# A change to a kernel

A Trainium2 kernel in raw Bass. Each change is traced through the code before it is run; then its result is given, and at the end why.

## The inputs

From the reference program:

~~~python
kernel_name = 'mk_perceiver_d2_seqx_r4_ae4c87'
~~~

The reference program's inputs, by name, type and shape:

~~~text
x: float32 [32, 64, 256]
ctx_1024: float32 [32, 256, 256]
mask_1x1xSxS2_ik1: int32 [1, 1, 64, 256]
L0_xattn_ln1_g: float32 [256]
L0_xattn_ln1_b: float32 [256]
L0_xattn_ln2_g: float32 [256]
L0_xattn_ln2_b: float32 [256]
L0_xattn_Wq: float32 [256, 1024]
L0_xattn_Wkv: float32 [256, 2048]
L0_xattn_Wo: float32 [1024, 256]
L0_attn_Wq: float32 [256, 256]
L0_attn_bq: float32 [256]
L0_attn_Wk: float32 [256, 256]
L0_attn_bk: float32 [256]
L0_attn_Wv: float32 [256, 256]
L0_attn_bv: float32 [256]
L0_attn_gamma: float32 [256]
L0_attn_beta: float32 [256]
L0_ffn_w_gate: int32 [768, 256]
L0_ffn_w_up: int32 [768, 256]
L0_ffn_w_down: int32 [256, 768]
L1_xattn_Wq: float32 [256, 256]
L1_xattn_bq: float32 [256]
L1_xattn_Wk: float32 [256, 256]
L1_xattn_bk: float32 [256]
L1_xattn_Wv: float32 [256, 256]
L1_xattn_bv: float32 [256]
L1_xattn_Wo: float32 [256, 256]
L1_xattn_bo: float32 [256]
L1_attn_ln_w: float32 [256]
L1_attn_ln_b: float32 [256]
L1_attn_Wi: float32 [64, 256]
L1_attn_bi: float32 [64]
L1_attn_Wf: float32 [64, 256]
L1_attn_bf: float32 [64]
L1_attn_Wz: float32 [64, 256]
L1_attn_bz: float32 [64]
L1_attn_Wo: float32 [64, 256]
L1_attn_bo: float32 [64]
L1_attn_Wp: float32 [256, 64]
L1_attn_bp: float32 [256]
L1_ffn_Wr: float32 [256, 8]
L1_ffn_br: float32 [8]
L1_ffn_W1: float32 [8, 256, 1024]
L1_ffn_b1: float32 [8, 1024]
L1_ffn_W2: float32 [8, 1024, 256]
L1_ffn_b2: float32 [8, 256]
~~~

## The kernel

This version passes the check below. Parts that the changes do not touch are left out, as marked.

~~~python
from contextlib import ExitStack
import concourse.bass as bass
from concourse import mybir
F32 = mybir.dt.float32
F32R = mybir.dt.float32r
I32 = mybir.dt.int32
ALU = mybir.AluOpType
ACT = mybir.ActivationFunctionType
AX = mybir.AxisListType
P = 128
D = 256
KD = D // P
B = 32
S = 64
S2 = 256
T = B * S
NT = T // P
# ... lines 18 to 27 left out
class Tools:
    def __init__(self, nc, ctx, stage):
        self.nc, self.ctx, self.stage = nc, ctx, stage
    def sb(self, name, shape, dt=F32):
        return self.ctx.enter_context(self.nc.sbuf_tensor(f"{self.stage}_{name}", shape, dt))
# ... lines 33 to 44 left out
    mm = None
# ... lines 46 to 50 left out
class TileStats:
# ... lines 52 to 68 left out
    def close(self, dve, c):
# ... lines 70 to 73 left out
        dve.tensor_tensor(tmp[:, 0, :], raw[:, :, 1], raw[:, :, 4], ALU.add).then_inc(self.stats, 1)
        dve.tensor_tensor(tmp[:, 1, :], raw[:, :, 1], raw[:, :, 4], ALU.subtract).then_inc(self.stats, 1)
        dve.tensor_tensor(tmp[:, 2, :], raw[:, :, 2], raw[:, :, 5], ALU.add).then_inc(self.stats, 1)
# ... lines 77 to 79 left out
        dve.tensor_scalar(tmp[:, 4, :], tmp[:, 2, :], self.gain / D, self.bias, ALU.mult, ALU.add).then_inc(self.stats, 1)
        dve.wait_ge(self.stats, base + 6)
        dve.scalar_tensor_tensor(out=self.vareps[:, at], in0=tmp[:, 3, :], scalar=0.25 * self.gain, in1=tmp[:, 4, :],
                                 op0=ALU.mult, op1=ALU.add).then_inc(self.stats, 1)
# ... lines 84 to 120 left out
class RightSide:
    def __init__(self, nc, ctx):
        self.nc, self.ctx = nc, ctx
    def sb(self, name, shape, dt=F32):
        return self.ctx.enter_context(self.nc.sbuf_tensor(f"right_{name}", shape, dt, side="right"))
def linear_feed(nc, k, x_sb, banks, w):
# ... lines 127 to 129 left out
    with ExitStack() as ctx:
# ... lines 131 to 191 left out
        def _(pool):
# ... lines 193 to 203 left out
            def add_beta(c):
                pool.wait_ge(l_xn, PER * (c + 1))
                at = slice(c * PER, (c + 1) * PER)
                pool.tensor_tensor(x_sb[:, at, :], x_sb[:, at, :], beta[:, :].unsqueeze(1).to_broadcast([P, PER, D]),
                                   ALU.add).then_inc(x_beta, 1)
# ... lines 209 to 234 left out
        def _(pe):
# ... lines 236 to 260 left out
            def states(t):
# ... lines 262 to 269 left out
                for b in range(2):
                    for m in range(KD):
                        mm = pe.matmul(st_bank[b][:, m * (P + 1):(m + 1) * (P + 1)],
                                       kk[b * S:(b + 1) * S, t % 2, m * P:(m + 1) * P],
                                       vext[b * S:(b + 1) * S, t % 2, m, :], start=True, stop=True)
                mm.then_inc(state_psum, 1)
            def contexts(t):
# ... lines 277 to 279 left out
                for b in range(2):
                    for m in range(KD):
                        at = t % PER * P + b * S
                        mm = pe.matmul(ctx_bank[b * S:(b + 1) * S, m * (P + 8):(m + 1) * (P + 8)],
                                       qt[:, t // PER % 2, m, at:at + S], kvm[:, t % 2, b, m, :], start=True, stop=True)
# ... lines 285 to 352 left out
        def _(act):
            def rows_apply(c):
                if c == Ahead.CHUNKS:
                    act.wait_ge(l_shift, 1)
                for i in range(PER):
                    t = PER * c + i
                    act.activation(xn[:, c % 2, i, :], x_sb[:, t, :], ACT.Identity, bias=shift_l[:, t:t + 1],
# ... lines 360 to 376 left out
            def ffn_apply(c):
                act.wait_ge(f_shift, c + 1)
                act.wait_ge(x_lin, PER * (c + 1))
                for i in range(PER):
                    t = PER * c + i
                    act.activation(fn[:, i, :], x_sb[:, t, :], ACT.Identity, bias=shift_f[:, t:t + 1],
# ... lines 383 to 430 left out
        def _(dve):
            def keys_values(t):
# ... lines 433 to 436 left out
                dve.tensor_tensor(kpre[:, t % 2, :], kv_bank[:, 0:D], bkv[:, 0:D], ALU.add).then_inc(k_pre, 1)
                dve.tensor_tensor(vext[:, t % 2, :, 0:P],
                                  kv_bank[:, D:2 * D].rearrange("p (m n) -> p m n", m=KD),
                                  bkv[:, D:2 * D].rearrange("p (m n) -> p m n", m=KD), ALU.add).then_inc(v_ready, 1)
# ... lines 441 to 451 left out
            def contexts(t):
# ... lines 453 to 465 left out
                dve.tensor_tensor(y[:, t % PER, :], ctxn[:, t % 2, :], xn[:, t // PER % 2, t % PER, :],
                                  ALU.add).then_inc(y_ready, 1)
# ... lines 468 to 470 left out
            def scale_rows(c):
                dve.wait_ge(norm_y.rstd_ready, c + 1)
                dve.wait_ge(x_beta, c + 1)
                for i in range(PER + 2):
# ... lines 475 to 478 left out
                    if 1 <= i <= PER:
                        dve.wait_ge(scaled, t)
                        dve.scalar_tensor_tensor(out=x_sb[:, t - 1, :], in0=y[:, i - 1, :], scalar=norm_y.rstd[:, t - 1:t],
                                                 in1=x_sb[:, t - 1, :], op0=ALU.mult, op1=ALU.add).then_inc(x_lin, 1)
                    if i >= 2:
                        dve.wait_ge(x_lin, t - 1)
                        norm_f.row(dve, x_sb[:, t - 2, :], t - 2)
                norm_f.close(dve, c)
            def rows_stats(c):
                for i in range(PER):
                    norm_l.row(dve, x_sb[:, PER * c + i, :], PER * c + i)
# ... lines 490 to 503 left out
            def residual(c, i):
                n = PER * c + i
                dve.wait_ge(down_psum, n + 1)
                dve.tensor_tensor(x_sb[:, n, :], x_sb[:, n, :], down_bank[n % 2][:, 0:D], ALU.add).then_inc(x_done, 1)
            def near_rows(c):
                dve.wait_ge(x_done, PER * (c + 1))
                for i in range(PER):
                    near.norm.row(dve, x_sb[:, PER * c + i, :], PER * c + i)
# ... lines 512 to 584 left out
def decoder(nc, k, x_sb, banks, w, out):
    HD, R = 16, 4
# ... lines 587 to 594 left out
    HALF_B = B // 2
    with ExitStack() as ctx:
# ... lines 597 to 608 left out
        with ExitStack() as inner:
            q_bd = Tools(nc, inner, "q").sb("bd", [P, B, KD, 2, S])
# ... lines 611 to 629 left out
        with ExitStack() as inner:
# ... lines 631 to 633 left out
            wo = att.sb("wo", [P, KD, D])
# ... lines 635 to 639 left out
            vz = att.sb("vz", [P, 2, 2, KD, R, 2 * W32])
            ones = att.sb("ones", [P, 2 * W32])
            mark = att.sb("mark", [P, 4])
            sc = att.sb("sc", [P, KD, R, S2])
            low = att.sb("low", [P, KD, R])
            p = att.sb("p", [P, KD, R, S2])
            pt = att.sb("pt", [P, KD, R, 2, P])
            rden = att.sb("rden", [P, KD * S])
            ot = att.sb("ot", [P, 2, KD, P])
# ... lines 649 to 664 left out
            return (lo if a else hi)[par][:, 1].rearrange("p (f n) -> p f n", f=NF)
        loads, consts, pre = sem("loads"), sem("consts"), sem("pre")
        a_xn, a_psum, a_xt = sem("a_xn"), sem("a_psum"), sem("a_xt")
        q_psum, q_act, q_dve = sem("q_psum"), sem("q_act"), sem("q_dve")
        ctx_in, c_hi, c_lo = [sem("ctx_in0"), sem("ctx_in1")], sem("c_hi"), sem("c_lo")
        k_psum, k_done, v_psum, v_done = sem("k_psum"), sem("k_done"), sem("v_psum"), sem("v_done")
        s_psum, s_low, p_ready, pt_psum, pt_done = sem("s_psum"), sem("s_low"), sem("p_ready"), sem("pt_psum"), sem("pt_done")
        o_psum, o_rec, o_read, w_psum, x_att = sem("o_psum"), sem("o_rec"), sem("o_read"), sem("w_psum"), sem("x_att")
        x_bo = sem("x_bo")
        late_loads, side_psum, b_cols, wr_split = sem("late_loads"), sem("side_psum"), sem("b_cols"), sem("wr_split")
        r_const = sem("r_const")
        r_xn, r_xt, r_gate, r_zo, r_out = sem("r_xn"), sem("r_xt"), sem("r_gate"), sem("r_zo"), sem("r_out")
        r_step, r_pre, r_exp, r_cell, r_tanh, r_h, x_bp = (sem(n) for n in
                                                           ("r_step", "r_pre", "r_exp", "r_cell", "r_tanh", "r_h", "x_bp"))
        m_xn, m_hi, m_lo = sem("m_xn"), sem("m_hi"), sem("m_lo")
        w_in, e_hi, e_lo = [sem("w_in0"), sem("w_in1")], sem("e_hi"), sem("e_lo")
        e_high, router_psum, gates_ready, b2_in = sem("e_high"), sem("router_psum"), sem("gates_ready"), sem("b2_in")
        h_psum, h_hi, h_f, h_lo = sem("h_psum"), sem("h_hi"), sem("h_f"), sem("h_lo")
        y_psum, y_read, x_step, x_done, stored = sem("y_psum"), sem("y_read"), sem("x_step"), sem("x_done"), sem("stored")
        proj_bank, s_bank, pt_bank, o_bank = banks[0], banks[2:6], banks[6:8], banks[1]
        h_bank, y_bank, router_bank = banks[2:4], banks[4:8], banks[0]
        s_q = -1.0 / HD ** 0.5
        in_slot = {}
        for c in range(NCH):
            for kind, first in (("rt", 11), ("rg", 13), ("ro", 17), ("mt", 23)):
                for j in range(2):
                    if 8 * c + first + j < B:
                        in_slot[8 * c + first + j] = (kind, c, j)
        in_step = {0: ("mt", 1, 1), 2: ("ro", 2, 0), 3: ("ro", 2, 1), 6: ("rt", 3, 0), 7: ("rt", 3, 1), 8: ("rg", 3, 0),
                   9: ("rg", 3, 1), 11: ("mt", 2, 0), 12: ("mt", 2, 1), 15: ("ro", 3, 0), 16: ("ro", 3, 1), 20: ("mt", 3, 0),
# ... lines 695 to 700 stand in the diff
            return {"rt": (r_xt, 2 * c + j + 1), "rg": ((r_gate, r_zo)[j], 2 * c + 2), "ro": (r_out, 2 * c + j + 1),
                    "mt": (m_lo, 2 * c + j + 1)}[kind]
        block = ctx.enter_context(nc.Block())
        @block.sync
        def _(sp):
            keys = rows(w["ctx_turned"])
            def context(i):
                if i >= 3:
                    sp.wait_ge(c_lo, i - 2)
                sp.dma_start(ctx_raw[:, i % 2], keys[:, :, i * 2 * S2:(i + 1) * 2 * S2]).then_inc(ctx_in[i % 2], 16)
            sp.dma_start(wo[:, :, :], rows(w["L1_xattn_Wo"])).then_inc(loads, 16)
            for half in range(2):
                sp.dma_start(mask_i[half * S:(half + 1) * S, :], w["mask_1x1xSxS2_ik1"]).then_inc(loads, 16)
            for t in range(2):
                sp.dma_start(bv[:, t, :], everywhere(w["L1_xattn_bv"])).then_inc(loads, 16)
            sp.dma_start(bo[:, :], everywhere(w["L1_xattn_bo"])).then_inc(loads, 16)
            with nc.allow_non_contiguous_dma(reason="vectors as columns"):
                sp.dma_start(lnw[:, :], column(w["L1_attn_ln_w"])).then_inc(late_loads, 16)
                sp.dma_start(lnb[:, :], column(w["L1_attn_ln_b"])).then_inc(late_loads, 16)
                sp.dma_start(wr[:, :, :], rows(w["L1_ffn_Wr"])).then_inc(late_loads, 16)
                for g, n in enumerate("ifzo"):
                    for half in range(2):
                        sp.dma_start(gate_bias[half * N:(half + 1) * N, g:g + 1],
                                     w[f"L1_attn_b{n}"].rearrange("(p a) -> p a", a=1)).then_inc(late_loads, 16)
            for g, n in enumerate("ifzo"):
                sp.dma_start(wg[:, :, g, :], rows(w[f"L1_attn_W{n}"])).then_inc(late_loads, 16)
            for half in range(2):
                sp.dma_start(wp[half * N:(half + 1) * N, :], w["L1_attn_Wp"]).then_inc(late_loads, 16)
            sp.dma_start(bp[:, :], everywhere(w["L1_attn_bp"])).then_inc(late_loads, 16)
            sp.dma_start(br[:, :], everywhere(w["L1_ffn_br"])).then_inc(late_loads, 16)
            sp.dma_start(b1r[:, :], w["L1_ffn_b1"].rearrange("e (f p) -> (e f) p", p=P)).then_inc(late_loads, 16)
            def load_weights(e):
                par = e % 2
                if e == 1:
                    sp.wait_ge(s_psum, B)
# ... lines 736 to 750 left out
            for c in range(NCH):
                sp.wait_ge(x_done, 4 * c + 4)
                sp.dma_start(out.rearrange("(t p) d -> p t d", p=P)[:, 4 * c:4 * c + 4, :],
                             x_sb[:, 4 * c:4 * c + 4, :]).then_inc(stored, 16)
# ... lines 755 to 762 left out
        def _(pool):
# ... lines 764 to 778 left out
            def output_bias(t):
                pool.wait_ge(r_xn, t + 1)
                pool.tensor_tensor(x_sb[:, t, :], x_sb[:, t, :], bp[:, :], ALU.add).then_inc(x_bp, 1)
# ... lines 782 to 787 left out
            for b in range(B):
# ... lines 789 to 801 left out
                    norm_r.power(pool, 3)
                if 3 <= g < 7:
                    output_bias(12 + g - 3)
                if g == 7:
                    norm_m.power(pool, 2)
                if g == 17:
                    norm_m.power(pool, 3)
        @block.tensor
        def _(pe):
            def turn_rows(c):
                for i in range(4):
                    t = 4 * c + i
                    pe.wait_ge(a_xn, t + 1)
                    if t >= 4:
                        pe.wait_ge(a_xt, t - 3)
                    for kd in range(KD):
                        mm = pe.transpose(banks[4 + i][:, kd * P:(kd + 1) * P], xn_a(t)[:, kd * P:(kd + 1) * P], k.ident[:, :])
                    mm.then_inc(a_psum, 1)
            def queries(c):
                pe.wait_ge(a_xt, 4 * c + 4)
                for m in range(KD):
                    if c >= 1:
                        pe.wait_ge((q_act, q_dve)[m], c)
                    for kd in range(KD):
                        mm = pe.matmul(s_bank[m][:, :], wq[:, kd, m * P:(m + 1) * P], xt_a(c)[:, kd, :],
                                       start=kd == 0, stop=kd == KD - 1)
                    mm.then_inc(q_psum, 1)
            def keys_proj(b):
                i, half = b // 2, b % 2
                if i >= 1:
# ... lines 832 to 839 stand in the diff
                mm.then_inc(k_psum, 1)
            def values_proj(b):
                i, half = b // 2, b % 2
                pe.wait_ge(k_done, b + 1)
                for t in range(2):
                    at = half * S2 + t * P
                    mm = product3(pe, proj_bank[:, t * D:(t + 1) * D], lambda a, kd: ctx_t[:, i % 2, a, kd, at:at + P],
                                  lambda a, kd: wv[:, a, kd, :])
                mm.then_inc(v_psum, 1)
            def energies(b):
                pe.wait_ge(k_done, b + 1)
                if b >= 1:
                    pe.wait_ge(s_low, 8 * b)
                for m in range(KD):
                    for r in range(R):
                        rows_r = slice(r * W32, (r + 1) * W32)
                        mm = pe.matmul(s_bank[r][:, m * S2:(m + 1) * S2], q_bd[rows_r, b, m].rearrange("p h q -> p (h q)"),
                                       kt[rows_r, b % 2, m, :], start=True, stop=True)
                mm.then_inc(s_psum, 1)
            def turn(b, m):
                for half in range(2):
                    pe.wait_ge(p_ready, 8 * b + 4 * m + 2 * half + 2)
                    if 2 * b + m >= 1:
                        pe.wait_ge(pt_done, 2 * (2 * b + m) - 1 + half)
                    if m == 1 and half == 1 and b in in_slot:
                        pe.wait_ge(*read_out(*in_slot[b]))
                    for n in range(2):
                        for t in range(2):
                            mm = pe.transpose(pt_bank[half][:, (2 * n + t) * P:(2 * n + t + 1) * P],
                                              p[:, m, 2 * half + n, t * P:(t + 1) * P], k.ident[:, :])
                    mm.then_inc(pt_psum, 1)
            def weigh(b, m):
                pe.wait_ge(pt_done, 2 * (2 * b + m) + 2)
                if m == 0:
# ... lines 874 to 879 stand in the diff
                            of = ones[:, par * W32:(par + 1) * W32] if what else vz[:, b % 2, t, m, r, par * W32:(par + 1) * W32]
                            mm = pe.matmul(o_bank[r * W32:(r + 1) * W32, (2 * what + m) * S:(2 * what + m + 1) * S], of,
                                           pt[:, m, r, t, par * S:(par + 1) * S], start=n == 0, stop=n == 3)
                if m == 1:
# ... lines 884 to 892 stand in the diff
                side = side_of(kind, c, j)
                if n >= 1:
                    pe.wait_ge(*read_out(*side_order[n - 1]))
                if kind in ("rt", "mt"):
                    pe.wait_ge(r_xn if kind == "rt" else m_xn, 4 * c + 2 * j + 2)
                    for i in range(2):
                        for kd in range(KD):
                            mm = pe.transpose(side[:, (2 * kd + i) * P:(2 * kd + i + 1) * P],
                                              (xn_r if kind == "rt" else xn_m)[:, 2 * j + i, kd * P:(kd + 1) * P], k.ident[:, :])
                if kind == "rg":
                    pe.wait_ge(r_xt, 2 * c + 2)
                    for g in range(2):
                        for half in range(2):
                            for kd in range(KD):
                                mm = pe.matmul(side[half * N:(half + 1) * N, g * SEG:(g + 1) * SEG], wg[:, kd, 2 * j + g, :],
                                               xt_r[:, kd, half * SEG:(half + 1) * SEG], start=kd == 0, stop=kd == KD - 1)
                if kind == "ro":
                    pe.wait_ge(r_h, c + 1)
                    for i in range(2):
                        mm = pe.matmul(side[:, i * D:(i + 1) * D], d1[j * N:(j + 1) * N, i * P:(i + 1) * P],
                                       wp[j * N:(j + 1) * N, :], start=True, stop=True)
                mm.then_inc(side_psum, 1)
            def hidden(e, n):
                c, at = n // NF, n % NF
                if n == 0:
                    pe.wait_ge(e_lo, 4 if e == 0 else 2 + 2 * e + 1)
                if e == 0 and at == 0:
                    pe.wait_ge(m_lo, 2 * c + 2)
                step = STEPS * e + n
                if step >= 2:
# ... lines 923 to 944 left out
            def router(c):
                pe.wait_ge(wr_split, 2)
                if c == 0:
                    pe.wait_ge(x_att, NT)
                for t in range(4 * c, 4 * c + 4):
                    mm = product3(pe, router_bank[:, t * E:(t + 1) * E], lambda a, kd: xt[:, c, a, kd, t % 4 * P:(t % 4 + 1) * P],
                                  lambda a, kd: wrs[:, a, kd, :])
                mm.then_inc(router_psum, 1)
            keys_proj(0)
            turn_rows(0)
            turn_rows(1)
            queries(0)
            values_proj(0)
            turn_rows(2)
            queries(1)
            turn_rows(3)
            queries(2)
            queries(3)
            pe.wait_ge(late_loads, 16 * 20)
            pe.wait_ge(a_xt, NT)
            pe.transpose(banks[7][:, 0:E * NF], b1r[:, :], k.ident[0:E * NF, 0:E * NF]).then_inc(side_psum, 1)
            pe.wait_ge(q_act, NCH)
            pe.wait_ge(q_dve, NCH)
            pe.wait_ge(b_cols, 1)
            pe.wait_ge(loads, 96)
            for b in range(B):
                energies(b)
                if b >= 1:
                    turn(b - 1, 1)
# ... lines 974 to 979 stand in the diff
                    values_proj(b + 1)
# ... lines 981 to 991 stand in the diff
                hidden(e, n % STEPS)
                if n == 1:
                    project_output(NT - 1)
                output((n - 1) // STEPS, (n - 1) % STEPS)
                if n - 1 in in_step:
                    if n == 1:
                        pe.wait_ge(o_read, B)
                    side_step(*in_step[n - 1])
                if n in (17, 18, 19, 26):
                    router((17, 18, 19, 26).index(n))
            output(E - 1, STEPS - 1)
        @block.scalar
        def _(act):
            def rows_turned(c):
                for i in range(4):
                    act.wait_ge(a_psum, 4 * c + i + 1)
                    act.copy(xt_a(c)[:, :, i * P:(i + 1) * P],
                             banks[4 + i][:, 0:D].rearrange("p (k n) -> p k n", k=KD)).then_inc(a_xt, 1)
            def queries(c):
                act.wait_ge(q_psum, KD * c + 1)
                for par in range(2):
                    ins = act.activation(q_bd[:, 8 * c:8 * c + 8, 0, par, :],
                                         s_bank[0][:, :].rearrange("p (b q) -> p b q", q=S), ACT.Identity,
                                         bias=q_bias[:, par, 0:1], scale=q_scale[:, par:par + 1])
                ins.then_inc(q_act, 1)
            def keys_proj(b):
                act.wait_ge(k_psum, b + 1)
                for m in range(KD):
                    ins = act.activation(kt[:, b % 2, m, :], proj_bank[:, m * S2:(m + 1) * S2], ACT.Identity,
# ... lines 1021 to 1088 left out
            for b in range(B):
# ... lines 1090 to 1094 left out
                for r in range(1, R):
                    weights_of(b, 0, r)
                if b + 1 < B:
                    keys_proj(b + 1)
                turn(b, 0)
                for r in range(R):
# ... lines 1101 to 1109 left out
            turn(B - 1, 1)
# ... lines 1111 to 1124 left out
        def _(dve):
# ... lines 1126 to 1132 left out
            def rows_stats(c):
                for t in range(4 * c, 4 * c + 4):
                    norm_a.row(dve, x_sb[:, t, :], t)
                norm_a.close(dve, c)
            def rows_apply(c):
                if c == Near.CHUNKS:
                    dve.wait_ge(norm_a.rstd_ready, 1)
                for t in range(4 * c, 4 * c + 4):
                    norm_a.apply(dve, xn_a(t), x_sb[:, t, :], t).then_inc(a_xn, 1)
            def queries(c):
                dve.wait_ge(q_psum, KD * c + 2)
                for par in range(2):
                    ins = dve.tensor_scalar(q_bd[:, 8 * c:8 * c + 8, 1, par, :],
                                            s_bank[1][:, :].rearrange("p (b q) -> p b q", q=S), q_scale[:, par:par + 1],
                                            q_bias[:, par, 1:2], ALU.mult, ALU.add)
                ins.then_inc(q_dve, 1)
            def values_proj(b):
                dve.wait_ge(v_psum, b + 1)
                if b >= 2:
                    dve.wait_ge(o_psum, b - 1)
                to = vz[:, b % 2].rearrange("p t m r e -> p (t m r e)").rearrange("p (u e) -> p u e", e=2 * W32)
                src = proj_bank[:, :].rearrange("p (u h e) -> p u h e", h=2, e=HD)
                bias = bv[:, :, :].rearrange("p t (u h e) -> p (t u) h e", h=2, e=HD)
                for par in range(2):
                    at = par * (W32 + HD)
                    ins = dve.tensor_tensor(to[:, :, at:at + HD], src[:, :, par, :], bias[:, :, par, :], ALU.add)
                ins.then_inc(v_done, 1)
            def lowest(b, m, first, last):
                dve.wait_ge(s_psum, b + 1)
                if b >= 1:
                    dve.wait_ge(p_ready, 8 * (b - 1) + 4 * m + last)
                at = 2 * m + first // 2
                dve.memset(mark[:, at:at + 1], 0.0)
                for r in range(first, last):
                    dve.tensor_tensor_reduce(sc[:, m, r, :], s_bank[r][:, m * S2:(m + 1) * S2], mask[:, :], 1.0, 3e38, ALU.add,
                                             ALU.min, low[:, m, r:r + 1]).then_inc(s_low, 1)
            def normalise(b):
                dve.wait_ge(o_psum, b + 1)
                i, half = b // 2, b % 2
                if i >= 2:
                    dve.wait_ge(w_psum, i - 1)
                dve.reciprocal(rden[:, :], o_bank[:, KD * S:2 * KD * S]).then_inc(o_rec, 1)
                dve.wait_ge(o_rec, b + 1)
                dve.tensor_tensor(ot[:, i % 2, :, half * S:(half + 1) * S], o_bank[:, 0:KD * S].rearrange("p (m q) -> p m q", q=S),
                                  rden[:, :].rearrange("p (m q) -> p m q", q=S), ALU.mult).then_inc(o_read, 1)
            def add_bias(i):
                dve.tensor_tensor(x_sb[:, i, :], x_sb[:, i, :], bo[:, :], ALU.add).then_inc(x_bo, 1)
# ... lines 1180 to 1186 stand in the diff
            def cell_apply(c):
                dve.wait_ge(norm_r.rstd_ready, c + 1)
                if c >= 1:
                    dve.wait_ge(r_xt, 2 * c)
                for i in range(4):
                    norm_r.apply(dve, xn_r[:, i, :], x_sb[:, 4 * c + i, :], 4 * c + i).then_inc(r_xn, 1)
            def cell_rows_high(c):
                dve.wait_ge(r_gate, 2 * c + 2)
                s.give(dve.tensor_scalar(li, li, -20.0, None, ALU.max))
                s.give(dve.tensor_scalar(lf, lf, -20.0, None, ALU.max))
                dve.wait_ge(s.sem, s.n)
                s.give(dve.tensor_copy(d1, li))
                dve.wait_ge(s.sem, s.n)
            def cell_run(c):
                seg = lambda v: v.rearrange("p (g s) -> p g s", s=S)
                s.give(dve.tensor_tensor(seg(d1)[:, :, 0:1], seg(li)[:, :, 0:1], seg(lf)[:, :, 0:1], ALU.max))
                dve.wait_ge(s.sem, s.n)
                s.give(dve.memset(seg(lf)[:, :, 0:1], FORGET))
                dve.wait_ge(s.sem, s.n)
                s.give(dve.tensor_tensor_scan(m_run, lf, d1, 0.0, ALU.add, ALU.max))
                dve.wait_ge(s.sem, s.n)
            def cell_weights(c):
                seg = lambda v: v.rearrange("p (g s) -> p g s", s=S)
                dve.tensor_tensor(d1, li, m_run, ALU.subtract).then_inc(r_pre, 1)
                fs = f[:, :].rearrange("p (g s) -> p g s", s=S)
                s.give(dve.tensor_tensor(fs[:, :, 1:S], seg(lf)[:, :, 1:S], seg(m_run)[:, :, 0:S - 1], ALU.add))
                s.give(dve.memset(fs[:, :, 0:1], FORGET))
                dve.wait_ge(s.sem, s.n)
                dve.tensor_tensor(f[:, :], f[:, :], m_run, ALU.subtract).then_inc(r_pre, 1)
            def cell_scan(c):
# ... lines 1217 to 1220 left out
                dve.tensor_tensor_scan(lf, f[:, :], d1, 0.0, ALU.mult, ALU.add).then_inc(r_cell, 1)
            def cell_output(c):
                dve.wait_ge(r_tanh, c + 1)
                dve.wait_ge(r_zo, 2 * c + 2)
                dve.scalar_tensor_tensor(out=d1, in0=o[:, :], scalar=1.0, in1=li, op0=ALU.add, op1=ALU.mult).then_inc(r_h, 1)
            def side_read(kind, c, j):
                side = side_of(kind, c, j)
                if kind == "rg" and j == 0:
                    dve.wait_ge(side_psum, side_place[kind, c, j] + 2)
                    for g, to in enumerate((li, lf)):
                        dve.tensor_scalar(to, side[:, g * SEG:(g + 1) * SEG], gate_bias[:, g:g + 1], 20.0, ALU.add,
                                          ALU.min).then_inc(r_gate, 1)
                if kind == "ro":
# ... lines 1234 to 1236 left out
                    dve.tensor_tensor(x_sb[:, t:t + 2, :], x_sb[:, t:t + 2, :], side[:, :].rearrange("p (t d) -> p t d", t=2),
                                      ALU.add).then_inc(r_out, 1)
                    dve.wait_ge(r_out, 2 * c + j + 1)
                    for i in range(2):
                        norm_m.row(dve, x_sb[:, t + i, :], t + i)
# ... lines 1242 to 1246 left out
            def moe_apply(c):
# ... lines 1248 to 1250 left out
                for i in range(4):
                    norm_m.apply(dve, xn_m[:, i, :], x_sb[:, 4 * c + i, :], 4 * c + i).then_inc(m_xn, 1)
# ... lines 1253 to 1308 left out
            for par in range(2):
                s.give(dve.tensor_reduce(own[:, par:par + 1], k.head_mask[:, :].rearrange("p (r a) -> p r a", a=2)[:, :, par],
                                         AX.X, ALU.add))
            dve.wait_ge(s.sem, s.n)
            s.give(dve.tensor_scalar(q_scale[:, :], own[:, :], s_q, None, ALU.mult))
            dve.wait_ge(s.sem, s.n)
            for par in range(2):
                s.give(dve.tensor_scalar(q_bias[:, par, :], bq[:, :], q_scale[:, par:par + 1], None, ALU.mult))
            dve.wait_ge(s.sem, s.n)
            dve.engine_nop().then_inc(pre, 1)
            rows_apply(1)
            rows_apply(2)
            rows_stats(3)
            queries(0)
            rows_apply(3)
            dve.wait_ge(loads, 96)
            dve.wait_ge(consts, 4)
            values_proj(0)
            queries(1)
            s.give(dve.tensor_scalar(mask[:, :], mask_i, 0.0, MASKED, ALU.is_equal, ALU.mult))
            queries(2)
            queries(3)
            def late_constants():
                dve.wait_ge(late_loads, 16 * 20)
                dve.tensor_scalar(wp[:, :], wp[:, :], 0.5, None, ALU.mult).then_inc(r_const, 1)
                dve.tensor_scalar(o_bias[:, :], gate_bias[:, 3:4], 0.5, None, ALU.mult).then_inc(r_const, 1)
                dve.wait_ge(wr_split, 1)
                dve.tensor_tensor(wrs[:, 1], wr[:, :, :], wrs[:, 0].bitcast(F32), ALU.subtract).then_inc(wr_split, 1)
            for b in range(B):
                slot_head(b)
# ... lines 1339 to 1352 stand in the diff
                slot_late(b)
                if b == 2:
                    late_constants()
            each = lambda v: v[:, :].unsqueeze(2).to_broadcast([P, NT, E])
            def go(ins):
                s.give(ins)
                dve.wait_ge(s.sem, s.n)
            def entmax():
                dve.wait_ge(router_psum, NCH)
                go(dve.tensor_tensor(xs[:, :, :], router_bank[:, 0:NT * E].rearrange("p (t e) -> p t e", e=E),
                                     br[:, :].unsqueeze(1).to_broadcast([P, NT, E]), ALU.add))
                go(dve.tensor_scalar(xs[:, :, :], xs[:, :, :], 0.5, None, ALU.mult))
                go(dve.tensor_reduce(top[:, :], xs[:, :, :], AX.X, ALU.max))
                s.give(dve.tensor_scalar(tau[:, :], top[:, :], 1.0, None, ALU.subtract))
                go(dve.tensor_scalar(dm[:, :], top[:, :], (1.0 / E) ** 0.5, None, ALU.subtract))
                go(dve.tensor_tensor(dm[:, :], dm[:, :], tau[:, :], ALU.subtract))
                go(dve.tensor_tensor(dif[:, :, :], xs[:, :, :], each(tau), ALU.subtract))
                go(dve.scalar_tensor_tensor(out=sq[:, :, :], in0=dif[:, :, :], scalar=0.0, in1=dif[:, :, :],
                                            op0=ALU.max, op1=ALU.mult))
                go(dve.tensor_reduce(f_lo[:, :], sq[:, :, :], AX.X, ALU.add))
                go(dve.tensor_scalar(f_lo[:, :], f_lo[:, :], 1.0, None, ALU.subtract))
                for it in range(BISECTIONS):
                    step = 0.5 ** (it + 1)
                    if 8 <= it < 24:
                        split_piece(2, it - 8)
                    go(dve.scalar_tensor_tensor(out=tau_m[:, :], in0=dm[:, :], scalar=step, in1=tau[:, :],
                                                op0=ALU.mult, op1=ALU.add))
                    go(dve.tensor_tensor(dif[:, :, :], xs[:, :, :], each(tau_m), ALU.subtract))
                    go(dve.scalar_tensor_tensor(out=sq[:, :, :], in0=dif[:, :, :], scalar=0.0, in1=dif[:, :, :],
                                                op0=ALU.max, op1=ALU.mult))
                    go(dve.tensor_reduce(f_m[:, :], sq[:, :, :], AX.X, ALU.add))
# ... lines 1384 to 1387 left out
                    go(dve.scalar_tensor_tensor(out=tau[:, :], in0=inc[:, :], scalar=step, in1=tau[:, :],
                                                op0=ALU.mult, op1=ALU.add))
                go(dve.tensor_reduce(f_m[:, :], sq[:, :, :], AX.X, ALU.add))
# ... lines 1391 to 1394 left out
            def weigh(e, c, src, last=False, pieces=()):
                for i in range(4):
                    t = 4 * c + i
                    if i < len(pieces):
                        split_piece(e + 1, pieces[i])
                    dve.scalar_tensor_tensor(out=x_sb[:, t, :], in0=src(t), scalar=xs[:, t, e:e + 1], in1=x_sb[:, t, :],
                                             op0=ALU.mult, op1=ALU.add).then_inc(x_done if last else x_step, 1)
                if not last:
                    weigh.steps += 4
                    dve.wait_ge(x_step, weigh.steps)
            weigh.steps = 0
            bias_of = lambda e: lambda t: b2[:, e, :]
            def weigh_first(c):
                for e in range(2):
                    weigh(e, c, lambda t: (kept if e else acc)[:, t, :])
                    weigh(e, c, bias_of(e))
            def add_output(e, c, split_next):
                chunk = NCH * e + c
                own_pieces = range(6 * c, min(6 * c + 6, 16)) if split_next else ()
                weigh(e, c, bias_of(e), pieces=own_pieces[0:3])
                dve.wait_ge(y_psum, chunk + 1)
                last = e == E - 1
                weigh(e, c, lambda t: y_bank[c % 2 * 2 + t % 4 // 2][:, t % 2 * D:(t % 2 + 1) * D], last,
# ... lines 1418 to 1420 left out
            normalise(B - 1)
# ... lines 1422 to 1457 left out
class RowStats:
# ... lines 1459 to 1471 left out
    def finish(self, dve, base):
        raw, tmp, n = self.raw, self.tmp, self.n
        dve.wait_ge(self.stats, base + n)
        dve.tensor_tensor(tmp[:, 0, :], raw[:, :, 1], raw[:, :, 4], ALU.add).then_inc(self.stats, 1)
        dve.tensor_tensor(tmp[:, 1, :], raw[:, :, 1], raw[:, :, 4], ALU.subtract).then_inc(self.stats, 1)
        dve.tensor_tensor(tmp[:, 2, :], raw[:, :, 2], raw[:, :, 5], ALU.add).then_inc(self.stats, 1)
# ... lines 1478 to 1480 left out
        dve.tensor_scalar(tmp[:, 4, :], tmp[:, 2, :], self.gain / D, self.bias, ALU.mult, ALU.add).then_inc(self.stats, 1)
        dve.wait_ge(self.stats, base + n + 6)
        dve.scalar_tensor_tensor(out=self.vareps[:, :], in0=tmp[:, 3, :], scalar=0.25 * self.gain, in1=tmp[:, 4, :],
                                 op0=ALU.mult, op1=ALU.add).then_inc(self.stats, 1)
# ... lines 1485 to 1491 left out
def latent_attention(nc, k, x_sb, banks, w):
    INNER = 1024
    HD = 64
    NU = INNER // P
    LK = S2 + S
    ALL = 2 * LK
    COUPLES = NT // 2
    with ExitStack() as ctx:
# ... lines 1500 to 1508 left out
        wo = tools.sb("wo", [P, 2, NU, D], F32R)
# ... lines 1510 to 1529 left out
        w_in = [sem(n + "_in") for n in ("wq", "wk", "wv", "wo")]
        w_hi = [sem(n + "_hi") for n in ("wq", "wk", "wv", "wo")]
        w_lo = [sem(n + "_lo") for n in ("wq", "wk", "wv", "wo")]
# ... lines 1533 to 1538 left out
        v_psum, v_done, l_psum, l_done = sem("v_psum"), sem("v_done"), sem("l_psum"), sem("l_done")
# ... lines 1540 to 1542 left out
        proj_bank, s_bank, pt_bank, o_bank, g_bank = banks[0:2], banks[2:4], (banks[4], banks[7]), banks[5], banks[6]
        weights = ((wq, "L0_xattn_Wq", 0), (None, "L0_xattn_Wkv", 0), (wv, "L0_xattn_Wkv", INNER), (wo, "L0_xattn_Wo", None))
# ... lines 1545 to 1570 left out
        def bank_of(kind, c, off, a):
            return proj_bank[place[kind, 2 * c + off, a] % 2]
        def read_out(kind, i, a):
            if kind == "g":
                return g_lo, 2 * (NU * i + a) + 2
            if kind == "v":
                return v_done, 8 * i + (a + 1)
# ... lines 1578 to 1599 left out
        def _(sp):
# ... lines 1601 to 1627 left out
            sp.dma_start(x_sb[:, 0:2, :], rows_x[:, 0:2, :]).then_inc(x_in[0], 16)
# ... lines 1629 to 1635 left out
            sp.dma_start(x_sb[:, 2:NT, :], rows_x[:, 2:NT, :]).then_inc(x_in[1], 16)
# ... lines 1637 to 1707 left out
        def _(pe):
# ... lines 1709 to 1738 left out
            def keys_weight(n):
                if n == 0:
                    pe.wait_ge(w_in[1], 16)
                for hp in (2 * n, 2 * n + 1):
                    for kd in range(KD):
                        at_w = kd * INNER + hp * P
                        mm = pe.transpose((s_bank + [o_bank, g_bank])[n][:, (hp % 2 * KD + kd) * P:(hp % 2 * KD + kd + 1) * P],
# ... lines 1746 to 1759 left out
            def values(c, off, a):
# ... lines 1761 to 1764 left out
                for n in range(2):
                    at_col = b * (LK + S) + n * P
# ... lines 1767 to 1777 left out
            def project_output(c, off, _a):
# ... lines 1779 to 1783 left out
                for hp in range(NU):
                    for j, (x, y) in enumerate(PASSES):
                        mm = pe.matmul(dst[:, 0:D], at[:, x, hp, :], wo[:, y, hp, :], start=hp == 0 and j == 0,
# ... lines 1787 to 1805 left out
            def weigh(c, off, hp):
                i = 2 * c + off
                if hp % 2 == 0:
                    pe.wait_ge(v_done, 8 * i + hp + 2)
                if hp % 4 == 0:
                    pe.wait_ge(l_done, 2 * i + hp // 4 + 1)
                wait(pe, o_lo, NU * i + hp)
                pe.wait_ge(pt_done, 16 * i + 2 * hp + 2)
                for b in range(2):
                    for t in range(3):
                        for h in range(2):
                            col = hp % 2 * P + h * HD
                            at_v, at_p = hp * P + h * HD, (2 if t == 2 else 3 * b + t) * P + h * S
                            of = v_l[:, b, at_v:at_v + HD] if t == 2 else v[:, hp // 2 % 2, 2 * b + t, col:col + HD]
                            mm = pe.matmul(o_bank[h * HD:(h + 1) * HD, b * S:(b + 1) * S], of, pt[:, at_p:at_p + S],
                                           start=t == 0, stop=t == 2)
                mm.then_inc(o_psum, 1)
            do = {"m": latents_turned, "t": context_turned, "q": queries, "g": query_keys, "v": values,
                  "l": latent_values, "w": project_output}
            def slot(c, off, s, first, last):
# ... lines 1826 to 1837 left out
                if begun:
                    weigh(c, *after(off, s, 1))
# ... lines 1840 to 1855 left out
            weigh(COUPLES - 1, 1, NU - 1)
            project_output(COUPLES - 1, 1, 0)
        @block.scalar
        def _(act):
# ... lines 1860 to 1878 left out
            def values(c, off, a):
                act.wait_ge(v_psum, 8 * (2 * c + off) + a + 1)
                vp, b = a // 2, a % 2
                act.copy(v[:, vp % 2, 2 * b:2 * b + 2, :].rearrange("p t n -> p (t n)"),
                         bank_of("v", c, off, a)[:, :]).then_inc(v_done, 1)
            def latent_values(c, off, a):
                act.wait_ge(l_psum, 2 * (2 * c + off) + a + 1)
                for b in range(2):
                    own = slice(b * S, (b + 1) * S)
                    ins = act.copy(v_l[own, b, a * 512:(a + 1) * 512], bank_of("l", c, off, a)[own, :])
                ins.then_inc(l_done, 1)
            def keys_weight(n):
                act.wait_ge(wk_psum, n + 1)
                act.copy(wk_t[:, 2 * n:2 * n + 2, :].rearrange("p u n -> p (u n)"), (s_bank + [o_bank, g_bank])[n][:, :]).then_inc(wk_done, 1)
            def query_keys(c, off, hp):
# ... lines 1894 to 1896 left out
                for h, bank in enumerate((g_bank, bank_of("g", c, off, hp))):
                    act.copy(qk[:, hp % 2, 0, :, :, h * S:(h + 1) * S],
# ... lines 1899 to 1908 left out
            def output(c, off, hp):
                act.wait_ge(o_psum, NU * (2 * c + off) + hp + 1)
                act.copy(at[:, 0, hp, :], o_bank[:, 0:P]).then_inc(o_hi, 1)
# ... lines 1912 to 1956 left out
        def _(dve):
# ... lines 1958 to 1993 left out
            def query_keys(c, off, hp):
                n = NU * (2 * c + off) + hp
                for h, bank in enumerate((g_bank, bank_of("g", c, off, hp))):
                    dve.wait_ge(g_hi, 2 * n + h + 1)
                    cols = lambda x: qk[:, hp % 2, x, :, :, h * S:(h + 1) * S]
# ... lines 1999 to 2004 left out
            def normalise(c, off, hp, h):
                u = 2 * hp + h
                now = 16 * (2 * c + off) + u + 1
                dve.wait_ge(p_exp, now)
                dve.reciprocal(rinv[:, u:u + 1], rsum[:, u:u + 1]).then_inc(p_inv, 1)
                dve.wait_ge(p_inv, now)
                cols = p[:, hp % 2, h * LK:(h + 1) * LK]
                dve.tensor_scalar(cols, cols, rinv[:, u:u + 1], None, ALU.mult).then_inc(p_ready, 1)
            def output(c, off, hp):
                dve.wait_ge(o_hi, NU * (2 * c + off) + hp + 1)
                dve.tensor_tensor(at[:, 1, hp, :], o_bank[:, 0:P], at[:, 0, hp, :].bitcast(F32),
                                  ALU.subtract).then_inc(o_lo, 1)
            def residual(c, off):
                i = 2 * c + off
                dve.wait_ge(w_psum, i + 1)
                dve.tensor_tensor(x_sb[:, i, :], x_sb[:, i, :], bank_of("w", c, off, 0)[:, 0:D], ALU.add).then_inc(x_done, 1)
            def latents_apply(t):
                norm_x.apply(dve, xl[:, t, :], x_sb[:, t, :], t - 2).then_inc(xl_ready, 1)
            def slot(c, off, s, first, last):
# ... lines 2024 to 2030 left out
                normalise(c, off, s, 0)
                normalise(c, off, s, 1)
                if first and off == 0:
# ... lines 2034 to 2036 left out
                    for t in range(2 * s + 2, min(2 * s + 4, NT)):
                        norm_x.row(dve, x_sb[:, t, :], t - 2)
# ... lines 2039 to 2047 left out
                if s == 4 and 1 <= i <= 4 * Ahead.CHUNKS:
                    dve.wait_ge(x_done, i)
                    k.ahead.norm.row(dve, x_sb[:, i - 1, :], i - 1)
# ... lines 2051 to 2070 left out
            for t in range(2):
                norm_a.row(dve, x_sb[:, t, :], t)
# ... lines 2073 to 2076 left out
            for t in range(2):
                norm_a.apply(dve, xl[:, t, :], x_sb[:, t, :], t).then_inc(xl_ready, 1)
# ... lines 2079 to 2093 left out
class Shared:
    def __init__(self, nc, ctx):
        self.nc, self.ctx, self.of_stage = nc, ctx, []
    def sem(self, name):
        return self.ctx.enter_context(self.nc.semaphore(name))
# ... lines 2099 to 2105 left out
def perceiver(nc, w, scratch, out):
    ctx = ExitStack()
    with ctx:
        k = Shared(nc, ctx)
        x_sb = ctx.enter_context(nc.sbuf_tensor("x_sb", [P, NT, D], F32))
        k.ident = ctx.enter_context(nc.sbuf_tensor("ident", [P, P], F32))
        k.head_mask = ctx.enter_context(nc.sbuf_tensor("head_mask", [P, 8], F32))
        banks = [ctx.enter_context(nc.psum_tensor(f"bank{i}", [P, 512], F32)) for i in range(8)]
        k.scratch = scratch
        with ExitStack() as inner:
            k.ahead = Ahead(nc, inner)
            latent_attention(nc, k, x_sb, banks, w)
# ... lines 2118 to 2120 left out
            linear_feed(nc, k, x_sb, banks, w)
            k.end_stage()
        decoder(nc, k, x_sb, banks, w, out)
# ... lines 2124 to 2126 left out
def kernel(**inputs):
# ... lines 2128 to 2134 left out
    laid["ctx_1024"] = laid["ctx_1024"].reshape(B * S2, D)
    laid["ctx_turned"] = laid["ctx_1024"].T
    laid["mask_1x1xSxS2_ik1"] = laid["mask_1x1xSxS2_ik1"].reshape(S, S2)
# ... lines 2138 to 2148 left out
    return r.results[0]["out_x"].reshape(B, S, D)
~~~

## The check

Each version is built for the chip and then run in the instruction-level simulator with its race detector on. The run must end, and the outputs must be finite and agree with the reference within bounds. A version can fail by a data race, a semaphore race, a deadlock, NaN or inf, wrong values, a read of memory that it has not written, or a refusal by the build. The simulator fills memory that was never written with NaN and refuses most reads of bytes that still belong to an earlier tile.

## Change 1, to the kernel above

~~~diff
--- before.py
+++ after.py
@@ -695,6 +695,8 @@
                    21: ("mt", 3, 1)}
         side_order = [in_slot[b] for b in sorted(in_slot)] + [in_step[n] for n in sorted(in_step)]
         side_place = {u: n for n, u in enumerate(side_order)}
+        def projected(i):
+            return proj_bank[:, 0:D] if i == NT - 1 else o_bank[:, 2 * KD * S:2 * KD * S + D]
         def side_of(kind, c, j):
             return banks[7] if side_place[kind, c, j] < len(in_slot) else banks[1]
         def read_out(kind, c, j):
@@ -832,8 +834,6 @@
                     pe.wait_ge(c_lo, i)
                 if b >= 1:
                     pe.wait_ge(v_done, b)
-                if b >= 4 and b % 2 == 0:
-                    pe.wait_ge(x_att, b // 2 - 1)
                 for m in range(KD):
                     mm = product3(pe, proj_bank[:, m * S2:(m + 1) * S2], lambda a, kd: wk[:, a, kd, m * P:(m + 1) * P],
                                   lambda a, kd: ctx_t[:, i % 2, a, kd, half * S2:(half + 1) * S2])
@@ -874,6 +874,8 @@
                     pe.wait_ge(v_done, b + 1)
                     if b >= 1:
                         pe.wait_ge(o_read, b)
+                if m == 0 and b >= 2:
+                    pe.wait_ge(x_att, (b + 1) // 2 - 1)
                 for what in range(2):
                     for n, (par, t) in enumerate(((0, 0), (0, 1), (1, 0), (1, 1))):
                         for r in range(R):
@@ -884,9 +886,10 @@
                     mm.then_inc(o_psum, 1)
             def project_output(i):
                 pe.wait_ge(o_read, 2 * i + 2)
-                pe.wait_ge(v_done, min(2 * i + 4, B))
+                if i == NT - 1:
+                    pe.wait_ge(v_done, B)
                 for m in range(KD):
-                    mm = pe.matmul(proj_bank[:, 0:D], ot[:, i % 2, m, :], wo[:, m, :], start=m == 0, stop=m == KD - 1)
+                    mm = pe.matmul(projected(i), ot[:, i % 2, m, :], wo[:, m, :], start=m == 0, stop=m == KD - 1)
                 mm.then_inc(w_psum, 1)
             def side_step(kind, c, j):
                 n = side_place[kind, c, j]
@@ -974,6 +977,7 @@
                 if b + 1 < B:
                     keys_proj(b + 1)
                 if b >= 1:
+                    weigh(b - 1, 0)
                     weigh(b - 1, 1)
                 turn(b, 0)
                 if b + 1 < B:
@@ -981,11 +985,11 @@
                 if b in in_slot:
                     pe.wait_ge(pt_done, 4 * b + 2)
                     side_step(*in_slot[b])
-                weigh(b, 0)
                 if b >= 2 and b % 2 == 0:
                     project_output(b // 2 - 1)
             turn(B - 1, 1)
             hidden(0, 0)
+            weigh(B - 1, 0)
             weigh(B - 1, 1)
             for n in range(1, E * STEPS):
                 e = n // STEPS
@@ -1180,7 +1184,7 @@
             def residual(i):
                 dve.wait_ge(w_psum, i + 1)
                 dve.wait_ge(x_bo, i + 1)
-                dve.tensor_tensor(x_sb[:, i, :], x_sb[:, i, :], proj_bank[:, 0:D], ALU.add).then_inc(x_att, 1)
+                dve.tensor_tensor(x_sb[:, i, :], x_sb[:, i, :], projected(i), ALU.add).then_inc(x_att, 1)
             def cell_rows(t):
                 dve.wait_ge(x_att, t + 1)
                 norm_r.row(dve, x_sb[:, t, :], t)
@@ -1339,14 +1343,13 @@
                 if b >= 3 and b % 2 == 1:
                     residual(b // 2 - 1)
                 lowest(b, 0, 0, R)
-                lowest(b, 1, 0, 2)
-                if b >= 1:
-                    normalise(b - 1)
-                lowest(b, 1, 2, R)
+                lowest(b, 1, 0, R)
                 if b % 2 == 0 and b // 2 + 1 < NT:
                     split_keys(b // 2 + 1)
                 if b % 2 == 1:
                     add_bias(b // 2)
+                if b >= 1:
+                    normalise(b - 1)
                 slot_early(b)
                 if b + 1 < B:
                     values_proj(b + 1)
~~~

### Trace

1. Hunks in order.
 - `projected(i)`: `proj_bank[:, 0:D]` (banks[0]) for i = 15, otherwise `o_bank[:, 256:512]` of banks[1].
 - `keys_proj`: the `x_att` wait for even b >= 4 goes.
 - `weigh`: for m == 0 and b >= 2, a new wait `x_att >= (b + 1) // 2 - 1`.
 - `project_output`: the `v_done` wait stays only for i = 15; the destination becomes `projected(i)`.
 - PE loop: `weigh(b, 0)` leaves the end of trip b; `weigh(b - 1, 0)` goes just before `weigh(b - 1, 1)`. After the loop, `weigh(B - 1, 0)` follows `hidden(0, 0)`.
 - DVE `residual` reads `projected(i)`.
 - DVE loop: the `lowest(b, 1, ...)` halves merge, and `normalise(b - 1)` moves behind `split_keys` and `add_bias`.

2. Space and shape of the new destination. `o_bank` is [P, 512] F32, one 2 KiB bank. `weigh` writes columns `(2 * what + m) * S`, at most 3*64 to 256, so 0:256. The projection takes 256:512. Bytes are disjoint and the output fits one bank. A DVE read of one PSUM operand plus SBUF `x_sb` is legal.

3. Accumulation flags. Does a `start=True` in `weigh` damage the finished projection? The Trainium skill's PSUM page states that the first matmul's flag clears written-bits, not data, over bank and quadrant. The projection's two matmuls (m = 0, 1) run back to back in PE order, with no `weigh` between them. In `weigh`, each r has its own quadrant, and the four n of one `what` are consecutive there. Closed.

4. `pt` and `vz` lifetimes after the move. `weigh(b - 1, 0)` reads `pt[:, 0]`; its overwrite comes from the evacuation of `turn(b, 0)`, which is issued on PE after both weighs of b-1 in trip b, and the TensorE page says matmuls complete in program order. `turn(b, 1)` is in trip b+1, later than `weigh(b - 1, 1)`. `vz[:, b % 2]` is rewritten by DVE `values_proj(b + 1)` after `o_psum >= b`, which `weigh(b - 1, 1)` gives. Closed.

5. Possible deadlock through the DVE reorder. In DVE trip b, `normalise(b - 1)` needs `o_psum >= b`, from PE trip b. That PE trip first needs `energies(b)` (`s_low >= 8*b`, DVE trip b-1), `turn(b - 1, 1)` (`p_ready` to 8b, fed by lowest of b-1) and `keys_proj(b + 1)` (`v_done >= b + 1`, DVE trip b-1). None needs something after `normalise(b - 1)`. The merged `lowest` waits `p_ready 8*(b-1)+4+R`, earlier work. `turn(b, 1)` waits for a side read, and on DVE that read followed `normalise(b - 1)`, under the same `weigh(b - 1, 1)` dependency, before the change too. The slot functions are partly left out, but `slot_early` and `slot_late` keep their place after the normalise. `values_proj(b + 1)` on DVE waits `o_psum >= b` and `v_psum`, both earlier in PE trip b. No cycle appears.

6. New `x_att` wait, by trips. `residual(i)` is DVE trip 2i+3. `weigh(3, 0)` runs in PE trip 4 and waits for 1: `residual(0)`, DVE trip 3. `weigh(5, 0)` waits for 2: `residual(1)`, DVE trip 5. `weigh(31, 0)` waits for 15: `residual(14)`, DVE trip 31. Each is reachable: `residual(i)` needs `w_psum >= i + 1`, from PE trip 2i+2. No deadlock.

7. Data in the projection columns. `project_output(0)` is at the end of PE trip 2; `project_output(1)` at the end of trip 4, after `weigh(3, 0)` waited `x_att >= 1`. So a projection is never overwritten before its read. Closed for bytes.

8. Bank sharing, `normalise` against `project_output`. `project_output(i)` waits `o_read >= 2*i + 2`, so `normalise(2i+1)` has finished. `normalise(2i+2)` follows `residual(i)`, which waited for `w_psum`. The next weigh waits `o_read`. Closed.

9. Bank sharing, `residual(i)` against the next weigh. Which weigh is issued first after `project_output(0)`? PE trip 3: `energies(3)`, `turn(2, 1)`, `keys_proj(4)`, `weigh(2, 0)`. Its new wait is (2+1)//2 - 1 = 0, which is always met. `residual(0)` is the first DVE work of trip 3 after `slot_head(3)`, reading banks[1] columns 256:512 on all 128 partitions. `weigh(2, 0)` writes banks[1] columns 0:256 on all four quadrants.

10. Does another wait order the pair? `energies(3)` needs `s_low >= 24`: lowest(2), DVE trip 2. `turn(2, 1)` needs `p_ready` up to 24 from lowest(2), and `pt_done` up to 10, the m = 0 evacuations. `keys_proj(4)` needs `c_lo >= 2`; `split_keys(2)` is called in DVE trip 2; and `v_done >= 4`, from `values_proj(3)` in DVE trip 2. Its wait `x_att >= 1` was the one removed. `weigh(2, 0)` needs `pt_done >= 10`, `v_done >= 3`, `o_read >= 2`. Every one is met by DVE work before trip 3. `residual(0)` waits only `w_psum >= 1` and `x_bo >= 1`, given before that weigh. So nothing printed orders the read against the write.

11. Middle and last trips. `weigh(16, 0)` in PE trip 17 waits 17//2 - 1 = 7, whereas `residual(7)` raises `x_att` to 8. `weigh(30, 0)` in trip 31 waits 14, whereas `residual(14)` raises it to 15. All even b from 2 to 30 have the gap; odd b have the right count.

12. Weight of this. The PSUM page says two engines on one bank and quadrant collide even at disjoint columns, a TensorE write against a VectorE read included, and that PSUM is to be guarded by bank and quadrant, not address. A check that looks only at bytes or at actual overlap in time might miss it, since several matmul groups separate the projection from the weigh.

13. Remaining places. `project_output(15)` writes banks[0] after `v_done >= 32`; `router` waits `x_att >= NT`. `side_step` on banks[1] starts after `o_read >= 32`, later in DVE order than `residual(14)`. `hidden(0, 0)` before the last weighs uses banks[2], as it already did before `weigh(B - 1, 1)`.

14. Forecast. Bytes, values and liveness hold. The one fault is the unordered same-bank pair `weigh(2i+2, 0)` and `residual(i)`, first met at `weigh(2, 0)` in trip 3. A race report for a PSUM bank conflict is the likely first failure; the reservation is whether the detector works per bank.

Verdict before the run: it fails with a data race (chance of passing: 32 in 100).

### Result

The version failed with a data race.

~~~text
PsumBankConflict: PSUM bank conflict (core 0): PE WRITE(bank1) and the earlier DVE READ(bank1) both use PSUM bank 1, partitions 0-31, and nothing orders them: the earlier instruction is DVE instruction #2165 and engine PE is only synchronized with DVE instructions through #2161.
Prior Instruction I-29707 : DVE TensorTensor wait:S[dec_x_bo]>=1 out=[dt.float32@x_sb_set:[[4096, 128], [1, 256]]] in=[dt.float32@x_sb_set:[[4096, 128], [1, 256]], dt.float32@bank1_set+256:[[512, 128], [1, 256]]] op=AluOpType.add  update:S[dec_x_att]++1
Current Instruction I-17907 :  PE Matmult wait:S[dec_x_att]>=0 out=[dt.float32@bank1_set:[[512, 32], [1, 64]]] in=[dt.float32@att_pt_set:[[2048, 128], [1, 64]], dt.float32@att_vz_set:[[2048, 128], [1, 32]]] start_tensor_calc=True stop_tensor_calc=False tile_size=(128, 32) tile_position=(0, 0) 
~~~

## Trying a fix

Steps 9 to 11 found this fault. The current PE Matmult, waiting for `dec_x_att` >= 0, is `weigh(2, 0)`; the earlier DVE #2165, reading `bank1_set+256`, is `residual(0)`, and PE is ordered only through #2161. A repair can make even b count the projection just issued: `b // 2`.

~~~diff
--- before.py
+++ after.py
@@ -876,5 +876,5 @@
                         pe.wait_ge(o_read, b)
                 if m == 0 and b >= 2:
-                    pe.wait_ge(x_att, (b + 1) // 2 - 1)
+                    pe.wait_ge(x_att, b // 2)
                 for what in range(2):
                     for n, (par, t) in enumerate(((0, 0), (0, 1), (1, 0), (1, 1))):
~~~

For b = 2i + 2 the wait now asks for i + 1, the count `residual(i)` gives; for odd b it stays unchanged. This includes `weigh(30, 0)`, waiting for 15. The removed `keys_proj` wait asked for the same counts in the same odd PE trips up to 29, so a deadlock is improbable. Trip 31 is new, but `residual(14)` precedes `lowest(31, ...)`. The left-out slot functions and another hidden fault of the moved weighs remain the risk. Chance of passing: 88 in 100.

The patched version passed the check.

The run confirms that `b // 2` restores the missing order and that no further fault showed under this check; the patched version was not run on a chip. The patch cures the fault. For odd b the count is unchanged. For even b it gives up the overlap of `weigh(2i+2, 0)` with `residual(i)`, a pair in one bank that has to be kept apart. The printed code shows no other place to mend.

## Why change 1 failed

The deciding rule comes from the checker's report and from the Trainium skill's PSUM page: two engines on one bank and quadrant collide even at disjoint columns. Before the change the projection went to `proj_bank`, and the deleted `x_att` wait in `keys_proj` kept that bank. By that page a chip may raise `PSUM_COLLISION` and return wrong data whenever the accesses overlap in time.

The trace in hindsight. The forecast was right, and by the real cause. Step 9 decided it, and step 10 went through the other waits. Step 11's counts recompute: 7 against 8 at b = 16, 14 against 15 at b = 30. Step 4 has one index wrong: `values_proj(b + 1)` rewrites `vz[:, (b + 1) % 2]`, the half that the weighs of b - 1 read, and not `vz[:, b % 2]`; its wait and its conclusion hold. Step 9 gives `weigh(2, 0)` too many columns: with m = 0 it writes columns 0:64 and 128:192 of banks[1], and the rest of 0:256 belongs to m = 1; the bank and the quadrants are as it says. The doubt in steps 12 and 14, whether the detector works per bank, is settled: it reported disjoint columns. Parts of steps 5 (slot functions), 10 (where `p_ready` and `pt_done` are raised) and 13 (the bank of `hidden(0, 0)`) rest on left-out lines. The trace named no second fault, and the patched version passed with only the count changed.

To carry over. When a result moves into the free columns of a PSUM bank that is already in use, count the wait before the next matmul into that bank for both parities of the loop index, and order it by bank and quadrant, not by columns.
